# A change to a kernel

A Trainium2 kernel in raw Bass. Each change is traced through the code before it is run; then its result is given, and at the end why.

## The inputs

From the reference program:

~~~python
kernel_name = 'mk_cond_resid_d2_seqx_r8_14b6c7'
~~~

The reference program's inputs, by name, type and shape:

~~~text
x: float32 [64, 32, 512]
itok_B_6_15: int32 [64]
itok_B_3_7: int32 [64]
L0_cond_base_weight: float32 [512, 512]
L0_cond_base_bias: float32 [512]
L0_cond_lora_A_w: float32 [32, 16, 512]
L0_cond_lora_B_w: float32 [32, 512, 16]
L1_cond_A: float32 [8, 512, 16]
L1_cond_B: float32 [8, 16, 512]
~~~

## The kernel

This version passes the check below.

~~~python
from contextlib import ExitStack
import concourse.bass as bass
from concourse import mybir
F32 = mybir.dt.float32
F32R = mybir.dt.float32r
I32 = mybir.dt.int32
U32 = mybir.dt.uint32
ALU = mybir.AluOpType
ACT = mybir.ActivationFunctionType
P = 128
B, S, D = 64, 32, 512
R = 16
N0, N1 = 32, 8
C = D // P
NB = P // S
NBLK = B * S // P
SLOTS = 3
WARM_UPS = 8
L0, L1 = 0, 1
HI, LO = 0, 1
GROUPS = (N0 + N1) * R // P
G_COL, BB_COL = D, D + P
ROW = BB_COL + 4
X_GROUPS = ((0, 1), (1, 2), (2, 3), (3, 4), (4, 6), (6, 8), (8, 12), (12, 16))
GATHERS = 4
ROW_BLOCKS = 3
def two_lora_layers(nc, x, ids0, ids1, weight, bias, lora_a, lora_b, l1_a, l1_b, out):
    x_squares_of = x.rearrange("b s (g e) -> g s b e", g=P // S)
    x_blocks = x.rearrange("(k a) s d -> k (a s) d", a=NB)
    out_blocks = out.rearrange("(k a) s d -> k (a s) d", a=NB)
    ctx = ExitStack()
    with ctx:
        def sb(name, shape, dtype=F32):
            return ctx.enter_context(nc.sbuf_tensor(name, shape, dtype))
        def sem(name):
            return ctx.enter_context(nc.semaphore(name))
        ids = sb("ids", [1, 2, B], I32)
        ids_all = sb("ids_all", [P, 2, NBLK, NB], I32)
        w_rows = sb("w_rows", [P, C, D])
        w_chunks = sb("w_chunks", [P, C, C, P])
        a_rows = sb("a_rows", [P, C, D])
        bw_rows = sb("bw_rows", [P, P, R])
        a1_rows = sb("a1_rows", [N1 * C, P, R])
        b1_rows = sb("b1_rows", [P, D])
        bias_all = sb("bias_all", [P, D])
        x_rows = sb("x_rows", [P, ROW_BLOCKS, D])
        x_squares = sb("x_squares", [P, B, P])
        ident = sb("ident", [P, P])
        batch_mask = sb("batch_mask", [P, NB, S])
        wd = sb("wd", [P, 2, C, P + D + P], F32R)
        table0_rounded = sb("table0_rounded", [P, N0, 2, C, R], F32R)
        table1_rounded = sb("table1_rounded", [P, N1, 2, C, R], F32R)
        bw_cols = sb("bw_cols", [P, C, N0 * R])
        b1_cols = sb("b1_cols", [P, C, P])
        bw_by_rank = sb("bw_by_rank", [P, R, P])
        a1_by_rank = sb("a1_by_rank", [N1 * C, R, P])
        row_ends = sb("row_ends", [P, GROUPS, ROW - D])
        ids_all_f = sb("ids_all_f", [P, 2, NBLK, NB])
        rank_mask = sb("rank_mask", [P, 2, NB])
        row_of_rank = sb("row_of_rank", [P, 2, NB], I32)
        row_of_rank_f = sb("row_of_rank_f", [P, 2, NB])
        row_terms = sb("row_terms", [P, NBLK, 2, NB])
        row_sums = sb("row_sums", [P, NBLK])
        rows = sb("rows", [P, NBLK], U32)
        bias_b1_terms = sb("bias_b1_terms", [P, D])
        gathered_rows = sb("gathered_rows", [P, GATHERS, ROW])
        xt = sb("xt", [P, 2, C, 2, P], F32R)
        up_rows = sb("up_rows", [P, 2, 2, D], F32R)
        g_sel = sb("g_sel", [P, 2, NB, 2, R])
        u_own = sb("u_own", [P, P])
        u_sel = sb("u_sel", [P, 2, 2, P], F32R)
        warm = sb("warm", [P, P])
        y = sb("y", [P, SLOTS, D])
        psum = ctx.enter_context(nc.psum_tensor("psum", [P, 8, D], F32))
        banks = [psum[:, i, :] for i in range(8)]
        HALF = D // 2
        SLOT_BANK = (3, 5, 1)
        U, XT = banks[0], banks[7]
        u_blocks = U[:, P:2 * P]
        u_now = U[:, 0:P]
        W_LEFT, D_AT, U_AT = (0, P), (P + D, 0), ((1, HALF), (0, 0))
        def bank_of(k, half):
            return banks[SLOT_BANK[k % SLOTS] + half]
        def products(k):
            at, left = SLOT_BANK[k % SLOTS], W_LEFT[k % 2]
            return psum[:, at:at + 2, left:left + HALF]
        def u_of(k):
            half, left = U_AT[k % 2]
            return bank_of(k, half)[:, left:left + P]
        by_rank_dram = nc.dram_tensor("by_rank", (GROUPS * P, ROW), F32, kind="Internal").ap()
        ids_in, ids_all_in, a_in, bw_in = sem("ids_in"), sem("ids_all_in"), sem("a_in"), sem("bw_in")
        w_in = [sem("w_in_first"), sem("w_in_second")]
        a1_in, b1_in, bias_in = sem("a1_in"), sem("b1_in"), sem("bias_in")
        table_stored = sem("table_stored")
        x_loaded = [sem(f"x_loaded_{g}") for g in range(len(X_GROUPS))]
        gathered = [sem(f"gathered_{s}") for s in range(GATHERS)]
        y_stored = [sem(f"y_stored_{s}") for s in range(SLOTS)]
        pool_step, zeros_ready = sem("pool_step"), sem("zeros_ready")
        ident_ready, masks_ready = sem("ident_ready"), sem("masks_ready")
        bw_by_rank_ready, a1_by_rank_ready = sem("bw_by_rank_ready"), sem("a1_by_rank_ready")
        rows_step, rows_ready, warm_ready = sem("rows_step"), sem("rows_ready"), sem("warm_ready")
        filled, act_drained, dve_drained = sem("filled"), sem("act_drained"), sem("dve_drained")
        w_plus, w_chunked, ids_f_ready = sem("w_plus"), sem("w_chunked"), sem("ids_f_ready")
        bias_b1_step, bias_b1_ready = sem("bias_b1_step"), sem("bias_b1_ready")
        xt_filled, u_filled, gh_filled, out_filled = sem("xt_filled"), sem("u_filled"), sem("gh_filled"), sem("out_filled")
        xt_hi_ready, xt_lo_ready = sem("xt_hi_ready"), sem("xt_lo_ready")
        sel0_ready, sel1_ready = sem("sel0_ready"), sem("sel1_ready")
        up_hi_ready, up_ready = sem("up_hi_ready"), sem("up_ready")
        g_ready = sem("g_ready")
        u_blocks_ready, u_own_ready = sem("u_blocks_ready"), sem("u_own_ready")
        u_hi_ready, u_ready = sem("u_hi_ready"), sem("u_ready")
        y_ready = sem("y_ready")
        FILL_BANK = {"w0": 1, "w1": 2, "w2": 5, "w3": 6, "b1": 0, "c1_0": 4, "bw0": 0, "bw1": 1, "bw2": 2,
                     "bw3": 5, "c1_1": 6, "g": 0, "a0": 1, "a1": 2, "a2": 5, "a3": 4}
        FILLS = list(FILL_BANK)
        ACT_DRAINS = ["w0", "w1", "w2", "w3", "c1_0", "c1_1", "g", "a0", "a1", "a2", "a3"]
        DVE_DRAINS = ["w0", "w1", "b1", "w2", "w3", "bw0", "bw1", "bw2", "bw3", "c1_0", "c1_1",
                      "a0", "a1", "a2", "a3"]
        def fill_of(name):
            return banks[FILL_BANK[name]]
        def wait_filled(engine, name):
            engine.wait_ge(filled, FILLS.index(name) + 1)
        def wait_drained(engine, name):
            if name in ACT_DRAINS:
                engine.wait_ge(act_drained, ACT_DRAINS.index(name) + 1)
            if name in DVE_DRAINS:
                engine.wait_ge(dve_drained, DVE_DRAINS.index(name) + 1)
        def chunk(rows_of, c):
            return rows_of.rearrange("p (m c) -> p c m", c=C)[:, c, :]
        def x_group(k):
            return [g for g, (first, end) in enumerate(X_GROUPS) if first <= k < end][0]
        def store_by_rank(queue, by_rank_part, n, row, c):
            view = by_rank_dram[row:row + n * R, c * P:(c + 1) * P].rearrange("(n r) o -> n r o", r=R)
            queue.dma_start(view, by_rank_part[bass.ds(c, n, step=C), :, :]).then_inc(table_stored, 16)
        block = ctx.enter_context(nc.Block())
        @block.sync
        def _(sp):
            def load_x(group):
                first, end = X_GROUPS[group]
                if first < ROW_BLOCKS:
                    sp.dma_start(x_rows[:, first, :], x_blocks[first, :, :]).then_inc(x_loaded[group], 16)
                    return
                for g in range(P // S):
                    sp.dma_start(x_squares[g * S:(g + 1) * S, first * NB:end * NB, :],
                                 x_squares_of[g, :, first * NB:end * NB, :]).then_inc(x_loaded[group], 16)
            w_view = weight.rearrange("(c p) d -> p c d", p=P)
            def load_w(half):
                oc = slice(half * C // 2, (half + 1) * C // 2)
                sp.dma_start(w_rows[:, oc, :], w_view[:, oc, :]).then_inc(w_in[half], 16)
            load_w(0)
            load_x(0)
            load_w(1)
            sp.dma_start(b1_rows[:, :], l1_b.rearrange("n r d -> (n r) d")).then_inc(b1_in, 16)
            sp.dma_start(bw_rows[:, :, :], lora_b.rearrange("n (c p) r -> (n c) p r", p=P)).then_inc(bw_in, 16)
            sp.dma_start(a1_rows[:, :, :], l1_a.rearrange("n (c p) r -> (n c) p r", p=P)).then_inc(a1_in, 16)
            load_x(1)
            sp.dma_start(a_rows[:, :, :], lora_a.rearrange("(g n) r d -> (n r) g d", g=C)).then_inc(a_in, 16)
            load_x(2)
            sp.wait_ge(bw_by_rank_ready, 2)
            for c in range(C):
                store_by_rank(sp, bw_by_rank, N0, 0, c)
            sp.wait_ge(a1_by_rank_ready, 1)
            for c in range(C):
                store_by_rank(sp, a1_by_rank, N1, N0 * R, c)
            sp.wait_ge(zeros_ready, 2)
            sp.wait_ge(bias_b1_ready, 1)
            wait_drained(sp, "g")
            sp.dma_start(by_rank_dram.rearrange("(g p) c -> p g c", p=P)[:, :, D:ROW], row_ends[:, :, :]).then_inc(table_stored, 16)
            load_x(3)
            for k in range(NBLK - 1):
                if k in (0, 1, 3, 6):
                    load_x(4 + (0, 1, 3, 6).index(k))
                sp.wait_ge(y_ready, k + 1)
                sp.dma_start(out_blocks[k, :, :], y[:, k % SLOTS, :]).then_inc(y_stored[k % SLOTS], 16)
            for half in range(2):
                cols = slice(half * HALF, (half + 1) * HALF)
                sp.wait_ge(y_ready, NBLK + half)
                sp.dma_start(out_blocks[NBLK - 1, :, cols], y[:, (NBLK - 1) % SLOTS, cols],
                             ).then_inc(y_stored[(NBLK - 1) % SLOTS], 16)
            for s in range(SLOTS):
                stores = len(range(s, NBLK, SLOTS)) + (s == (NBLK - 1) % SLOTS)
                sp.wait_ge(y_stored[s], 16 * stores)
        def adapters_of(engine, k, layer):
            _, values = nc.values_load_multi_w_load_instructions(
                ids[0:1, layer, k * NB:(k + 1) * NB], engines=[engine.engine], min_val=0,
                max_val=(N0, N1)[layer] - 1,
                skip_runtime_bounds_check_because="the inputs index the adapter tables")
            return values
        @block.gpsimd
        def _(pool):
            nc.gpsimd.memset(ident[:, :], 0.0).then_inc(pool_step, 1)
            nc.gpsimd.memset(rank_mask[:, :, :], 1.0).then_inc(pool_step, 1)
            nc.gpsimd.memset(batch_mask[:, :, :], 1.0).then_inc(pool_step, 1)
            nc.gpsimd.memset(g_sel[:, :, :, :, :], 0.0).then_inc(pool_step, 1)
            pool.wait_ge(pool_step, 4)
            nc.gpsimd.affine_select(out=ident[:, :], in_=ident[:, :], compare_op=ALU.not_equal, fill=1.0,
                                    base=0, pattern=[[-1, P]], channel_multiplier=1).then_inc(ident_ready, 1)
            nc.gpsimd.iota(row_of_rank[:, :, :], pattern=[[(N0 - 1) * R, 2], [-2 * R, NB]], base=0,
                           channel_multiplier=1).then_inc(pool_step, 1)
            bands = ((rank_mask[:, :, :], [[-R, 2], [-2 * R, NB]], [[R, 2], [2 * R, NB]], R),
                     (batch_mask[:, :, :], [[-S, NB], [0, S]], [[S, NB], [0, S]], S))
            for band, below, above, height in bands:
                nc.gpsimd.affine_select(out=band, in_=band, compare_op=ALU.is_ge, fill=0.0, base=0,
                                        pattern=below, channel_multiplier=1).then_inc(pool_step, 1)
            pool.wait_ge(pool_step, 7)
            pool.wait_ge(ident_ready, 1)
            for band, below, above, height in bands:
                nc.gpsimd.affine_select(out=band, in_=band, compare_op=ALU.is_ge, fill=0.0, base=height - 1,
                                        pattern=above, channel_multiplier=-1).then_inc(masks_ready, 1)
            for s in range(2):
                nc.gpsimd.affine_select(out=g_sel[:, s, :, :, :], in_=g_sel[:, s, :, :, :],
                                        compare_op=ALU.not_equal, fill=1.0, base=0, pattern=[[-1, P]],
                                        channel_multiplier=1).then_inc(masks_ready, 1)
            nc.gpsimd.memset(row_ends[:, :, BB_COL - D:ROW - D], 0.0).then_inc(zeros_ready, 1)
            nc.gpsimd.tensor_copy(row_ends[:, GROUPS - 1, 0:P], ident[:, :]).then_inc(zeros_ready, 1)
            for oc in range(C - 1):
                pool.wait_ge(w_plus, oc + 1)
                nc.gpsimd.tensor_copy(w_chunks[:, oc, :, :],
                                      w_rows[:, oc, :].rearrange("p (m c) -> p c m", c=C)).then_inc(w_chunked, 1)
            pool.wait_ge(a1_in, 16)
            nc.gpsimd.tensor_copy(a1_by_rank[:, :, :], a1_rows[:, :, :].rearrange("p o r -> p r o")).then_inc(a1_by_rank_ready, 1)
            pool.wait_ge(bias_in, 16)
            pool.wait_ge(b1_in, 16)
            nc.gpsimd.tensor_tensor(out=bias_b1_terms[:, :], in0=b1_rows[:, :], in1=bias_all[:, :],
                                    op=ALU.mult).then_inc(bias_b1_step, 1)
            pool.wait_ge(ids_f_ready, 1)
            pool.wait_ge(masks_ready, 1)
            nc.gpsimd.tensor_copy(row_of_rank_f[:, :, :], row_of_rank[:, :, :]).then_inc(rows_step, 1)
            pool.wait_ge(rows_step, 1)
            for layer in (L0, L1):
                nc.gpsimd.tensor_tensor(
                    out=row_terms[:, :, layer, :], in0=ids_all_f[:, layer, :, :],
                    in1=row_of_rank_f[:, layer, :].unsqueeze(1).to_broadcast([P, NBLK, NB]),
                    op=ALU.add).then_inc(rows_step, 1)
            pool.wait_ge(rows_step, 3)
            for layer in (L0, L1):
                nc.gpsimd.tensor_tensor(
                    out=row_terms[:, :, layer, :], in0=row_terms[:, :, layer, :],
                    in1=rank_mask[:, layer, :].unsqueeze(1).to_broadcast([P, NBLK, NB]),
                    op=ALU.mult).then_inc(rows_step, 1)
            pool.wait_ge(rows_step, 5)
            nc.gpsimd.tensor_tensor(out=row_terms[:, :, L0, :], in0=row_terms[:, :, L0, :],
                                    in1=row_terms[:, :, L1, :], op=ALU.add).then_inc(rows_step, 1)
            pool.wait_ge(rows_step, 6)
            nc.gpsimd.tensor_tensor(out=row_terms[:, :, L0, 0:2], in0=row_terms[:, :, L0, 0:2],
                                    in1=row_terms[:, :, L0, 2:4], op=ALU.add).then_inc(rows_step, 1)
            pool.wait_ge(rows_step, 7)
            nc.gpsimd.tensor_tensor(out=row_sums[:, :].unsqueeze(2), in0=row_terms[:, :, L0, 0:1],
                                    in1=row_terms[:, :, L0, 1:2], op=ALU.add).then_inc(rows_step, 1)
            pool.wait_ge(rows_step, 8)
            nc.gpsimd.tensor_copy(rows[:, :], row_sums[:, :]).then_inc(rows_ready, 1)
            def gather(k):
                if k >= GATHERS:
                    pool.wait_ge(up_ready, k - GATHERS + 1)
                    pool.wait_ge(g_ready, k - GATHERS + 1)
                    pool.wait_ge(u_own_ready, k - GATHERS + 1)
                nc.gpsimd.indirect_dma_start(out=gathered_rows[:, k % GATHERS, :], out_offset=None, in_=by_rank_dram[:, :],
                                             in_offset=bass.IndirectOffsetOnAxis(ap=rows[:, k:k + 1], axis=0),
                                             ).then_inc(gathered[k % GATHERS], 16)
            def g_select(k):
                n1 = adapters_of(pool, k, L1)
                pool.wait_ge(gathered[k % GATHERS], 16 * (k // GATHERS) + 16)
                if k >= 2:
                    pool.wait_ge(gh_filled, k - 1)
                for b in range(NB):
                    last = nc.gpsimd.tensor_tensor(
                        out=g_sel[:, k % 2, b, L1, :], in0=gathered_rows[:, k % GATHERS, bass.ds(n1[b] * R + G_COL, R)],
                        in1=batch_mask[:, b, 0:R], op=ALU.mult)
                last.then_inc(g_ready, 1)
            def up_low(k):
                pool.wait_ge(up_hi_ready, k + 1)
                nc.gpsimd.tensor_tensor(out=up_rows[:, k % 2, LO, :], in0=gathered_rows[:, k % GATHERS, 0:D],
                                        in1=up_rows[:, k % 2, HI, :], op=ALU.subtract).then_inc(up_ready, 1)
            pool.wait_ge(rows_ready, 1)
            pool.wait_ge(ids_in, 32)
            pool.wait_ge(masks_ready, 4)
            pool.wait_ge(table_stored, (2 * C + 1) * 16)
            gather(0)
            gather(1)
            gather(2)
            for k in range(NBLK):
                g_select(k)
                up_low(k)
                if k + 3 < NBLK:
                    gather(k + 3)
        HALVES = ((HI, HI), (HI, LO), (LO, HI))
        @block.tensor
        def _(pe):
            pe.wait_ge(warm_ready, 1)
            for _ in range(WARM_UPS):
                nc.tensor.matmul(XT[:, 0:P], warm[:, :], warm[:, :], start=True, stop=True)
            pe.wait_ge(ident_ready, 1)
            def w_fill(oc):
                pe.wait_ge(w_plus, oc + 1)
                for c in range(C):
                    last = nc.tensor.transpose(fill_of(f"w{oc}")[:, c * P:(c + 1) * P],
                                               chunk(w_rows[:, oc, :], c), ident[:, :])
                last.then_inc(filled, 1)
            def c1_chunk(c):
                at = fill_of(f"c1_{c // 2}")[:, (c % 2) * P:(c % 2 + 1) * P]
                for oc in range(C):
                    last = nc.tensor.matmul(at, w_chunks[:, oc, c, :], b1_cols[:, oc, :],
                                            start=(oc == 0), stop=(oc == C - 1))
                if c % 2 == 1:
                    last.then_inc(filled, 1)
            def base(k, chunks, with_d=True, halves=range(2)):
                left = W_LEFT[k % 2]
                regions = [(left, left + HALF, P), (left, left + HALF, P + HALF)]
                if with_d:
                    at_half, at = U_AT[k % 2]
                    start = min(at, left)
                    regions[at_half] = (start, start + HALF + P, min(D_AT[k % 2], P + at_half * HALF))
                for c in chunks:
                    for n, (x_part, w_part) in enumerate(HALVES):
                        for half in halves:
                            start, end, col = regions[half]
                            last = nc.tensor.matmul(bank_of(k, half)[:, start:end], xt[:, k % 2, c, x_part, :],
                                                    wd[:, w_part, c, col:col + end - start],
                                                    start=(c == 0 and n == 0), stop=(c == C - 1 and n == 2))
                if with_d and C - 1 in chunks and U_AT[k % 2][0] in halves:
                    last.then_inc(u_filled, 1)
            def x_fill(k):
                if k >= 1:
                    pe.wait_ge(xt_lo_ready, k)
                pe.wait_ge(x_loaded[x_group(k)], 16)
                for c in range(C):
                    last = nc.tensor.transpose(XT[:, c * P:(c + 1) * P], chunk(x_rows[:, k, :], c), ident[:, :])
                last.then_inc(xt_filled, 1)
            def wait_x(k):
                pe.wait_ge(xt_hi_ready, k + 1)
                pe.wait_ge(xt_lo_ready, k + 1)
            def wait_d(k):
                pe.wait_ge(sel0_ready, k + 1)
                pe.wait_ge(sel1_ready, k + 1)
            def wait_slot(k):
                if k >= SLOTS:
                    pe.wait_ge(y_ready, k - SLOTS + 1)
            def add_gh(k):
                pe.wait_ge(u_own_ready, k + 1)
                pe.wait_ge(g_ready, k + 1)
                nc.tensor.matmul(u_now, g_sel[:, k % 2, :, :, :], u_own[:, :],
                                 start=True, stop=True).then_inc(gh_filled, 1)
            def up(k, by_half=False):
                pe.wait_ge(up_ready, k + 1)
                pe.wait_ge(u_ready, k + 1)
                for half in range(2):
                    for u_part, r_part in HALVES:
                        last = nc.tensor.matmul(products(k)[:, half, :], u_sel[:, k % 2, u_part, :],
                                                up_rows[:, k % 2, r_part, half * HALF:(half + 1) * HALF],
                                                start=False, stop=True, skip_group_check=True)
                    if half == 1 or by_half:
                        last.then_inc(out_filled, 1)
            for oc in (0, 1):
                w_fill(oc)
            x_fill(0)
            for oc in (2, 3):
                w_fill(oc)
            pe.wait_ge(b1_in, 16)
            for c in range(C):
                last = nc.tensor.transpose(fill_of("b1")[:, c * P:(c + 1) * P], b1_rows[:, c * P:(c + 1) * P],
                                           ident[:, :])
            last.then_inc(filled, 1)
            wait_x(0)
            wait_drained(pe, "w1")
            base(0, range(C), halves=[0])
            wait_drained(pe, "b1")
            pe.wait_ge(w_chunked, C)
            c1_chunk(0)
            c1_chunk(1)
            pe.wait_ge(bw_in, 16)
            for q, earlier in enumerate(("b1", "w0", "w1", "w2")):
                wait_drained(pe, earlier)
                for r in range(4):
                    last = nc.tensor.transpose(fill_of(f"bw{q}")[:, r * P:(r + 1) * P], bw_rows[:, :, 4 * q + r],
                                               ident[:, :])
                last.then_inc(filled, 1)
            x_fill(1)
            wait_drained(pe, "w3")
            c1_chunk(2)
            c1_chunk(3)
            wait_drained(pe, "bw3")
            for g in range(4):
                for oc in range(C):
                    last = nc.tensor.matmul(fill_of("g")[:, g * P:(g + 1) * P], bw_cols[:, oc, g * P:(g + 1) * P],
                                            b1_cols[:, oc, :], start=(oc == 0), stop=(oc == C - 1))
            last.then_inc(filled, 1)
            pe.wait_ge(a_in, 16)
            for g, earlier in enumerate(("bw1", "bw2", "bw3", "c1_0")):
                wait_drained(pe, earlier)
                for c in range(C):
                    last = nc.tensor.transpose(fill_of(f"a{g}")[:, c * P:(c + 1) * P],
                                               chunk(a_rows[:, g, :], c), ident[:, :])
                last.then_inc(filled, 1)
            wait_x(1)
            wait_drained(pe, "c1_1")
            base(1, range(C), halves=[1])
            x_fill(2)
            wait_drained(pe, "a3")
            wait_d(0)
            base(0, range(C), halves=[1])
            wait_d(1)
            base(1, range(C), halves=[0])
            wait_x(2)
            base(2, range(C), halves=[0])
            add_gh(0)
            wait_d(2)
            base(2, [0, 1], halves=[1])
            up(0)
            base(2, [2, 3], halves=[1])
            add_gh(1)
            for k in range(3, NBLK - 1):
                wait_x(k)
                wait_d(k)
                wait_slot(k)
                base(k, [0])
                if k == 3:
                    up(1)
                    base(k, [1])
                add_gh(k - 1)
                base(k, range(2 if k == 3 else 1, C))
                up(k - 1)
            k = NBLK - 1
            wait_x(k)
            wait_d(k)
            wait_slot(k)
            d_half, other_half = U_AT[k % 2][0], 1 - U_AT[k % 2][0]
            base(k, [0], halves=[d_half])
            add_gh(k - 1)
            base(k, range(1, C), halves=[d_half])
            base(k, range(0, C - 1), halves=[other_half])
            add_gh(k)
            up(k - 1)
            base(k, [C - 1], halves=[other_half])
            up(k, by_half=True)
        def by_adapter(g):
            return fill_of(f"a{g}").rearrange("p (c n r) -> p n c r", c=C, r=R)
        def w_columns(part, oc):
            return wd[:, part, :, P + oc * P:P + (oc + 1) * P]
        def c1_by_adapter(h):
            return fill_of(f"c1_{h}")[:, 0:D // 2].rearrange("p (c n r) -> p n c r", c=C // 2, r=R)
        def chunked(bank):
            return bank.rearrange("p (c m) -> p c m", c=C)
        def selected(k, b, layer):
            col = D_AT[k % 2] + (b * 2 + layer) * R
            return wd[:, :, :, col:col + R]
        @block.scalar
        def _(act):
            def copy(dst, src):
                return nc.scalar.activation(dst, src, ACT.Copy)
            def xt_high(k):
                act.wait_ge(xt_filled, k + 1)
                if k >= 2:
                    act.wait_ge(u_filled, k - 1)
                copy(xt[:, k % 2, :, HI, :], chunked(XT)).then_inc(xt_hi_ready, 1)
            def select(k, layer, n=None):
                ready, table = ((sel0_ready, table0_rounded), (sel1_ready, table1_rounded))[layer]
                if k >= 2:
                    act.wait_ge(u_filled, k - 1)
                n = n or adapters_of(act, k, layer)
                for b in range(NB):
                    last = copy(selected(k, b, layer), table[:, bass.ds(n[b], 1), :, :, :])
                last.then_inc(ready, 1)
            def up_high(k):
                act.wait_ge(gathered[k % GATHERS], 16 * (k // GATHERS) + 16)
                if k >= 2:
                    act.wait_ge(out_filled, k - 1)
                copy(up_rows[:, k % 2, HI, :], gathered_rows[:, k % GATHERS, 0:D]).then_inc(up_hi_ready, 1)
            def u_high(k):
                act.wait_ge(gh_filled, k + 1)
                if k >= 2:
                    act.wait_ge(out_filled, k - 1)
                copy(u_sel[:, k % 2, HI, :], u_now).then_inc(u_hi_ready, 1)
            for layer, ids_of in ((L0, ids0), (L1, ids1)):
                act.dma_start(ids[0:1, layer, :], ids_of.rearrange("(a k) -> a k", a=1)).then_inc(ids_in, 16)
            def w_high(oc):
                wait_filled(act, f"w{oc}")
                copy(w_columns(HI, oc), chunked(fill_of(f"w{oc}"))).then_inc(act_drained, 1)
            w_high(0)
            w_high(1)
            xt_high(0)
            w_high(2)
            w_high(3)
            for layer, ids_of in ((L0, ids0), (L1, ids1)):
                act.dma_start(ids_all[:, layer, :, :].rearrange("p k b -> p (k b)"),
                              ids_of.rearrange("(a k) -> a k", a=1).to_broadcast([P, B])).then_inc(ids_all_in, 16)
            act.dma_start(bias_all[:, :], bias.rearrange("(a n) -> a n", a=1).to_broadcast([P, D])).then_inc(bias_in, 16)
            act.wait_ge(ids_in, 32)
            first = {(k, layer): adapters_of(act, k, layer) for k in range(2) for layer in (L0, L1)}
            act.wait_ge(bw_in, 16)
            copy(bw_by_rank[:, 0:R // 2, :], bw_rows[:, :, 0:R // 2].rearrange("p o r -> p r o")).then_inc(bw_by_rank_ready, 1)
            def c1_high(h):
                wait_filled(act, f"c1_{h}")
                chunks = slice(h * C // 2, (h + 1) * C // 2)
                copy(table1_rounded[:, :, HI, chunks, :], c1_by_adapter(h)).then_inc(act_drained, 1)
            c1_high(0)
            xt_high(1)
            c1_high(1)
            wait_drained(act, "c1_1")
            select(0, L1, first[0, L1])
            select(1, L1, first[1, L1])
            wait_filled(act, "g")
            copy(row_ends[:, 0:N0 * R // P, 0:P], fill_of("g").rearrange("p (g m) -> p g m", m=P)).then_inc(act_drained, 1)
            for g in range(4):
                wait_filled(act, f"a{g}")
                copy(table0_rounded[:, g * 8:g * 8 + 8, HI, :, :], by_adapter(g)).then_inc(act_drained, 1)
            wait_drained(act, "a3")
            select(0, L0, first[0, L0])
            select(1, L0, first[1, L0])
            xt_high(2)
            select(2, L0)
            select(2, L1)
            up_high(0)
            xt_high(3)
            u_high(0)
            select(3, L0)
            up_high(1)
            select(3, L1)
            u_high(1)
            up_high(2)
            for k in range(3, NBLK - 1):
                select(k + 1, L0)
                select(k + 1, L1)
                u_high(k - 1)
                xt_high(k + 1)
                up_high(k)
            u_high(NBLK - 2)
            up_high(NBLK - 1)
            u_high(NBLK - 1)
        @block.vector
        def _(dve):
            def low(dst, whole, high):
                return nc.vector.tensor_tensor(out=dst, in0=whole, in1=high, op=ALU.subtract)
            def x_turn(k):
                group = x_group(k)
                if k >= 1:
                    dve.wait_ge(xt_lo_ready, k)
                dve.wait_ge(x_loaded[group], 16 * (P // S))
                nc.vector.transpose(out=XT.rearrange("p (c b s) -> p b c s", c=C, b=NB),
                                    in_=x_squares[:, k * NB:(k + 1) * NB, :].rearrange("p b (i c) -> p b c i", c=C),
                                    ).then_inc(xt_filled, 1)
            def xt_low(k):
                dve.wait_ge(xt_hi_ready, k + 1)
                low(xt[:, k % 2, :, LO, :], chunked(XT), xt[:, k % 2, :, HI, :]).then_inc(xt_lo_ready, 1)
            def turn_u(k):
                dve.wait_ge(u_filled, k + 1)
                if k >= 1:
                    dve.wait_ge(u_own_ready, k)
                nc.vector.transpose(out=u_blocks, in_=u_of(k)).then_inc(u_blocks_ready, 1)
            def own_u(k):
                dve.wait_ge(u_blocks_ready, k + 1)
                dve.wait_ge(gathered[k % GATHERS], 16 * (k // GATHERS) + 16)
                if k >= 1:
                    dve.wait_ge(gh_filled, k)
                nc.vector.scalar_tensor_tensor(out=u_own[:, :], in0=u_blocks,
                                               scalar=gathered_rows[:, k % GATHERS, BB_COL:BB_COL + 1],
                                               in1=batch_mask[:, :, :].rearrange("p b s -> p (b s)"),
                                               op0=ALU.add, op1=ALU.mult).then_inc(u_own_ready, 1)
            def u_low(k):
                dve.wait_ge(u_hi_ready, k + 1)
                low(u_sel[:, k % 2, LO, :], u_now, u_sel[:, k % 2, HI, :]).then_inc(u_ready, 1)
            def finish(k):
                dve.wait_ge(out_filled, k + 1)
                if k >= SLOTS:
                    dve.wait_ge(y_stored[k % SLOTS], 16 * (k // SLOTS))
                nc.vector.tensor_tensor(out=y[:, k % SLOTS, :].rearrange("p (h n) -> p h n", h=2), in0=products(k),
                                        in1=bias_all[:, :].rearrange("p (h n) -> p h n", h=2),
                                        op=ALU.add).then_inc(y_ready, 1)
            nc.vector.memset(warm[:, :], 0.0).then_inc(warm_ready, 1)
            dve.wait_ge(ident_ready, 1)
            for half in range(2):
                dve.wait_ge(w_in[half], 16)
                for oc in (2 * half, 2 * half + 1):
                    diagonal = w_rows[:, oc, oc * P:(oc + 1) * P]
                    nc.vector.tensor_tensor(out=diagonal, in0=diagonal, in1=ident[:, :], op=ALU.add).then_inc(w_plus, 1)
            def w_low(oc):
                dve.wait_ge(act_drained, ACT_DRAINS.index(f"w{oc}") + 1)
                low(w_columns(LO, oc), chunked(fill_of(f"w{oc}")), w_columns(HI, oc)).then_inc(dve_drained, 1)
            w_low(0)
            w_low(1)
            xt_low(0)
            wait_filled(dve, "b1")
            nc.vector.tensor_copy(b1_cols[:, :, :], chunked(fill_of("b1"))).then_inc(dve_drained, 1)
            dve.wait_ge(w_plus, C)
            nc.vector.tensor_copy(w_chunks[:, C - 1, :, :],
                                  w_rows[:, C - 1, :].rearrange("p (m c) -> p c m", c=C)).then_inc(w_chunked, 1)
            w_low(2)
            w_low(3)
            dve.wait_ge(bw_in, 16)
            nc.vector.tensor_copy(bw_by_rank[:, R // 2:R, :],
                                  bw_rows[:, :, R // 2:R].rearrange("p o r -> p r o")).then_inc(bw_by_rank_ready, 1)
            for q in range(4):
                wait_filled(dve, f"bw{q}")
                nc.vector.tensor_copy(bw_cols[:, :, :].rearrange("p c (n r) -> p c n r", r=R)[:, :, :, 4 * q:4 * q + 4],
                                      fill_of(f"bw{q}").rearrange("p (r n c) -> p c n r", n=N0, c=C)).then_inc(dve_drained, 1)
            def c1_low(h):
                chunks = slice(h * C // 2, (h + 1) * C // 2)
                dve.wait_ge(act_drained, ACT_DRAINS.index(f"c1_{h}") + 1)
                low(table1_rounded[:, :, LO, chunks, :], c1_by_adapter(h),
                    table1_rounded[:, :, HI, chunks, :]).then_inc(dve_drained, 1)
            c1_low(0)
            xt_low(1)
            c1_low(1)
            dve.wait_ge(ids_all_in, 32)
            nc.vector.tensor_scalar(out=ids_all_f[:, :, :, :], in0=ids_all[:, :, :, :], scalar1=float(R), scalar2=None,
                                    op0=ALU.mult).then_inc(ids_f_ready, 1)
            dve.wait_ge(bias_b1_step, 1)
            dve.wait_ge(zeros_ready, 2)
            nc.vector.reduce_sum(row_ends[:, GROUPS - 1, BB_COL - D:BB_COL - D + 1], bias_b1_terms[:, :],
                                 axis=mybir.AxisListType.X).then_inc(bias_b1_ready, 1)
            for g in range(4):
                dve.wait_ge(act_drained, ACT_DRAINS.index(f"a{g}") + 1)
                low(table0_rounded[:, g * 8:g * 8 + 8, LO, :, :], by_adapter(g),
                    table0_rounded[:, g * 8:g * 8 + 8, HI, :, :]).then_inc(dve_drained, 1)
            dve.wait_ge(masks_ready, 2)
            dve.wait_ge(bias_in, 16)
            turn_u(0)
            xt_low(2)
            x_turn(3)
            own_u(0)
            xt_low(3)
            u_low(0)
            turn_u(1)
            own_u(1)
            finish(0)
            u_low(1)
            for k in range(3, NBLK):
                turn_u(k - 1)
                own_u(k - 1)
                finish(k - 2)
                if k + 1 < NBLK:
                    x_turn(k + 1)
                u_low(k - 1)
                if k + 1 < NBLK:
                    xt_low(k + 1)
            turn_u(NBLK - 1)
            own_u(NBLK - 1)
            u_low(NBLK - 1)
            finish(NBLK - 2)
            last_slot = (NBLK - 1) % SLOTS
            dve.wait_ge(y_stored[last_slot], 16 * ((NBLK - 1) // SLOTS))
            for half in range(2):
                cols = slice(half * HALF, (half + 1) * HALF)
                dve.wait_ge(out_filled, NBLK + half)
                nc.vector.tensor_tensor(out=y[:, last_slot, cols], in0=products(NBLK - 1)[:, half, :],
                                        in1=bias_all[:, cols], op=ALU.add).then_inc(y_ready, 1)
_INPUTS = ["x", "itok_B_6_15", "itok_B_3_7", "L0_cond_base_weight", "L0_cond_base_bias",
           "L0_cond_lora_A_w", "L0_cond_lora_B_w", "L1_cond_A", "L1_cond_B"]
def kernel(**inputs):
    import numpy as np
    import concourse.bacc as bacc
    from concourse.bass_utils import run_bass_kernel_spmd
    nc = bacc.Bacc("TRN2", target_bir_lowering=False, num_devices=1)
    arrays, args = {}, []
    for name in _INPUTS:
        a = np.ascontiguousarray(inputs[name])
        arrays[f"in_{name}"] = a
        args.append(nc.dram_tensor(f"in_{name}", a.shape, mybir.dt.from_np(a.dtype), kind="ExternalInput").ap())
    out = nc.dram_tensor("out", (B, S, D), F32, kind="ExternalOutput").ap()
    two_lora_layers(nc, *args, out)
    return run_bass_kernel_spmd(nc, [arrays], core_ids=[0]).results[0]["out"]
~~~

## The check

Each version is built for the chip and then run in the instruction-level simulator with its race detector on. The run must end, and the outputs must be finite and agree with the reference within bounds. A version can fail by a data race, a semaphore race, a deadlock, NaN or inf, wrong values, a read of memory that it has not written, or a refusal by the build. The simulator fills memory that was never written with NaN and refuses most reads of bytes that still belong to an earlier tile. The race detector takes semaphore waits and drains, with what follows from them, as order. Queue order serves between TensorE's matmuls and transposes, except in the row-tile case below; on another engine it does not order a compute instruction's write after an earlier compute instruction's read, whatever the distance. It also counts as data races, when nothing orders them, two engines on one PSUM bank and 32-partition quadrant, reads included; two matmuls from different row tiles of one tiling mode into one bank and quadrant; and two Pool instructions in which different Q7 cores both read or both write the same 16 partitions, the cores being counted from each operand's start partition. A wait on an engine's compute instruction covers its earlier compute instructions. Most reads of SBUF or PSUM bytes last written under another tensor's name are refused, padding included.

## Change 1, to the kernel above

~~~diff
--- before.py
+++ after.py
@@ -111,9 +111,9 @@
         u_hi_ready, u_ready = sem("u_hi_ready"), sem("u_ready")
         y_ready = sem("y_ready")
         FILL_BANK = {"w0": 1, "w1": 2, "w2": 5, "w3": 6, "b1": 0, "c1_0": 4, "bw0": 0, "bw1": 1, "bw2": 2,
-                     "bw3": 5, "c1_1": 6, "g": 0, "a0": 1, "a1": 2, "a2": 5, "a3": 4}
+                     "bw3": 5, "c1_1": 6, "a0": 1, "a1": 2, "a2": 5, "a3": 4, "g": 0}
         FILLS = list(FILL_BANK)
-        ACT_DRAINS = ["w0", "w1", "w2", "w3", "c1_0", "c1_1", "g", "a0", "a1", "a2", "a3"]
+        ACT_DRAINS = ["w0", "w1", "w2", "w3", "c1_0", "c1_1", "a0", "a1", "a2", "a3", "g"]
         DVE_DRAINS = ["w0", "w1", "b1", "w2", "w3", "bw0", "bw1", "bw2", "bw3", "c1_0", "c1_1",
                       "a0", "a1", "a2", "a3"]
         def fill_of(name):
@@ -378,12 +378,6 @@
             wait_drained(pe, "w3")
             c1_chunk(2)
             c1_chunk(3)
-            wait_drained(pe, "bw3")
-            for g in range(4):
-                for oc in range(C):
-                    last = nc.tensor.matmul(fill_of("g")[:, g * P:(g + 1) * P], bw_cols[:, oc, g * P:(g + 1) * P],
-                                            b1_cols[:, oc, :], start=(oc == 0), stop=(oc == C - 1))
-            last.then_inc(filled, 1)
             pe.wait_ge(a_in, 16)
             for g, earlier in enumerate(("bw1", "bw2", "bw3", "c1_0")):
                 wait_drained(pe, earlier)
@@ -391,15 +385,20 @@
                     last = nc.tensor.transpose(fill_of(f"a{g}")[:, c * P:(c + 1) * P],
                                                chunk(a_rows[:, g, :], c), ident[:, :])
                 last.then_inc(filled, 1)
-            wait_x(1)
-            wait_drained(pe, "c1_1")
-            base(1, range(C), halves=[1])
-            x_fill(2)
+            wait_drained(pe, "bw3")
+            for g in range(4):
+                for oc in range(C):
+                    last = nc.tensor.matmul(fill_of("g")[:, g * P:(g + 1) * P], bw_cols[:, oc, g * P:(g + 1) * P],
+                                            b1_cols[:, oc, :], start=(oc == 0), stop=(oc == C - 1))
+            last.then_inc(filled, 1)
             wait_drained(pe, "a3")
             wait_d(0)
             base(0, range(C), halves=[1])
+            wait_x(1)
+            x_fill(2)
+            wait_drained(pe, "c1_1")
             wait_d(1)
-            base(1, range(C), halves=[0])
+            base(1, range(C))
             wait_x(2)
             base(2, range(C), halves=[0])
             add_gh(0)
@@ -498,13 +497,13 @@
             wait_drained(act, "c1_1")
             select(0, L1, first[0, L1])
             select(1, L1, first[1, L1])
-            wait_filled(act, "g")
-            copy(row_ends[:, 0:N0 * R // P, 0:P], fill_of("g").rearrange("p (g m) -> p g m", m=P)).then_inc(act_drained, 1)
             for g in range(4):
                 wait_filled(act, f"a{g}")
                 copy(table0_rounded[:, g * 8:g * 8 + 8, HI, :, :], by_adapter(g)).then_inc(act_drained, 1)
             wait_drained(act, "a3")
             select(0, L0, first[0, L0])
+            wait_filled(act, "g")
+            copy(row_ends[:, 0:N0 * R // P, 0:P], fill_of("g").rearrange("p (g m) -> p g m", m=P)).then_inc(act_drained, 1)
             select(1, L0, first[1, L0])
             xt_high(2)
             select(2, L0)
~~~

### Trace

1. Diff, hunk by hunk.
 - Hunk 1: "g" (bank 0) moves to the end of `FILL_BANK`/`FILLS` and to the end of `ACT_DRAINS`. This renumbers the `filled` and `act_drained` thresholds.
 - Hunk 2: the 16 PE matmuls of g, with `wait_drained(pe, "bw3")`, leave their place before the a fills.
 - Hunk 3: they return after the a fills. `base(1, range(C), halves=[1])` and `halves=[0]` merge into one `base(1, range(C))` after `wait_d(1)`. `wait_x(1)`, `x_fill(2)` and the c1_1 wait move after `base(0, range(C), halves=[1])`.
 - Hunk 4: ACT's copy of g into `row_ends` moves from before the a copies to between `select(0, L0)` and `select(1, L0)`.

2. Do the counts still match issue order? PE fills run w0, w1, w2, w3, b1, c1_0, bw0 to bw3, c1_1, a0 to a3, g: 16 entries in the new `FILLS` order, so a3 is 15 and g is 16. ACT drains run w0 to w3, c1_0, c1_1, a0 to a3, g, so a3 waits for 10 and g for 11. Before, a3 was 11 and g was 7. `DVE_DRAINS` is untouched, with a3 at 15. Names and numbers agree.

3. Does the moved g fill read finished data and enter a free bank 0? `wait_drained(pe, "bw3")` means dve_drained >= 9, which covers the b1 and bw0 drains, the earlier users of bank 0, and all of `bw_cols` and `b1_cols`. The a fills use banks 1, 2, 5 and 4 with their own waits on bw1, bw2, bw3 and c1_0. The fill side closes.

4. Is there a cycle? ACT's `wait_filled(act, "g")` needs filled 16. PE reaches that after the a fills, which need `a_in`, c1_0 and the bw drains, none of which lies behind the g copy on ACT. PE's `wait_d(0)` needs `select(0, L0)`, issued before the g wait. `wait_d(1)` needs `select(1, L0)`, after the g copy, but g was filled earlier on PE. SP's `wait_drained(sp, "g")` asks for 11, which arrives. No cycle appears.

5. Merged `base(1)`: slot 1 uses banks 5 and 6. Bank 5 held a2, drained under the a3 wait (act 10, dve 15); bank 6 held c1_1, which has its own wait. For k=1, `U_AT` is (0, 0), so half 0 covers columns 0:384 and half 1 covers 128:384, each opening its own bank once. The u_filled increment sits on the last half-1 matmul, after every read of `xt[:, 1]`, and guards `xt_high(3)` and `select(3)` at 2. `x_fill(2)` keeps its wait xt_lo_ready >= 2 for bank 7. This closes.

6. Who else touches bank 0 after g? `U = banks[0]`, and `u_blocks = U[:, P:2 * P]`. DVE's first writer is `turn_u(0)`: `dve.wait_ge(u_filled, k + 1)`, so u_filled >= 1, then `nc.vector.transpose(out=u_blocks, in_=u_of(k))`. It writes columns 128:256 of bank 0. ACT's g copy reads `fill_of("g")`, columns 0:512 of bank 0. What orders the read before that write?
 - u_filled 1 comes from `base(0, range(C), halves=[1])`, since `U_AT[0]` has half 1.
 - PE's waits before it are a3 (act_drained 10, dve_drained 15), sel0_ready 1 and sel1_ready 1.
 - On ACT, drain 10 is the a3 copy and sel0_ready 1 is the last copy of `select(0, L0)`. Both stand before the g copy, which makes drain 11.
 - DVE's own preceding waits are act_drained 7 to 10 for the a lows, then masks_ready and bias_in. None reaches 11.

 Before the change, g was drain 7, and the a3 wait at 11 covered it. Now nothing covers it.

7. Could another path order it? The g copy reaches DVE through SP's row_ends store, table_stored, the gathers and `gathered[0]`, but that wait is in `own_u(0)`, after `turn_u(0)`. `select(1, L0)` sits after the g copy and feeds only `wait_d(1)`, which follows the u_filled 1 increment. `turn_u(0)` has no `u_own_ready` wait at k=0. So ACT's read and DVE's write overlap on the same bytes, and on one bank and quadrants, without order. The Trainium skill's PSUM page says two engines on one bank and quadrant collide and that hardware does not arbitrate.

8. Is add_gh(0), the TensorE write of bank 0 columns 0:128, safe? It waits u_own_ready 1, which follows gathered and so SP's g wait at 11. That one is ordered.

9. Weighing: counts, waits and merged accumulation hold. The one fault found, unordered on every schedule even if ACT usually finishes first, is `turn_u(0)` writing bank 0 against ACT's g read. The forecast is a data race reported there.

Verdict before the run: it fails with a data race (chance of passing: 5 in 100).

### Result

The version failed with a data race.

~~~text
PsumBankConflict: PSUM bank conflict (core 0): DVE WRITE(psum) and the earlier Activation READ(psum) both use PSUM bank 0, partitions 0-31, and nothing orders them: the earlier instruction is Activation instruction #31 and engine DVE is only synchronized with Activation instructions through #30.
Prior Instruction I-1994 : ACT Activation wait:S[filled]>=16 out=[dt.float32@row_ends_set:[[660, 128], [132, 4], [1, 128]]] in=[dt.float32@psum_set:[[4096, 128], [1, 512]], 0, 1, 0] func=ActivationFunctionType.Copy  update:S[act_drained]++1
Current Instruction I-3277 : DVE StreamTranspose wait:S[u_filled]>=1 out=[dt.float32@psum_set+128:[[4096, 128], [1, 128]]] in=[dt.float32@psum_set+2304:[[4096, 128], [1, 128]]]  update:S[u_blocks_ready]++1
~~~

## Trying a fix

Step 6 found this. Activation #31 is the copy of g out of bank 0, drain 11; DVE is synchronized only through #30, and its StreamTranspose with u_filled >= 1 is `turn_u(0)`. The repair must put drain 11 before `turn_u(0)` on DVE and leave the moved g where it is.

~~~diff
--- before.py
+++ after.py
@@ -613,4 +613,5 @@
             dve.wait_ge(masks_ready, 2)
             dve.wait_ge(bias_in, 16)
+            wait_drained(dve, "g")
             turn_u(0)
             xt_low(2)
~~~

`wait_drained(dve, "g")` resolves to act_drained >= 11 alone, so the read of bank 0 ends before `turn_u(0)` writes it. Later bank 0 writers follow DVE's steps. No cycle arises: the g copy needs filled 16 and the a3 drains, whose DVE part (15) is issued before the new wait. Counts are unchanged. What remains is a fault hidden in the merged `base(1)` or the moved `x_fill(2)`; the recount finds none. Chance of passing: 93 in 100.

The patched version passed the check.

The run confirms that the patch cures the fault: in the simulator (no chip run) one wait on drain 11 orders the g copy's read before `turn_u(0)`. It keeps the whole change and gives up only the forbidden overlap on bank 0. A `wait_drained(pe, "g")` before `base(0, range(C), halves=[1])` would also order the two through u_filled, but it would hold those matmuls too. That place was not run.

## Why change 1 failed

The rule that decides the case is in the check: two engines on one bank and quadrant are a data race when nothing orders them; the Trainium skill's PSUM page says that two engines there at once collide, and that hardware does not arbitrate. Before the change g was drain 7, so the a-drain waits covered its read. A chip would be exposed too: an overlap in time raises an error and can return wrong data, and a late read would put transposed values into `row_ends`.

The trace in hindsight. The forecast was right. Step 6 decided it, with "None reaches 11", and step 7 closed the other paths. Both hold against the message.

To carry over. When a drain of a shared PSUM bank is moved later in its engine's queue and its semaphore count is renumbered, check that each later user of that bank on another engine is still ordered after the drain, since waits on lower counts alone no longer cover it.
